# A change to a kernel

A Trainium2 kernel in raw Bass. Each change is traced through the code before it is run; then its result is given, and at the end why.

## The inputs

From the reference program:

~~~python
kernel_name = 'mk_macaron_d2_jaxref_r8_ab7d76'
~~~

The reference program's inputs, by name, type and shape:

~~~text
L0_attn_x: float32 [4, 1024, 256]
L0_attn_Wq: float32 [256, 256]
L0_attn_bq: float32 [256]
L0_attn_Wk: float32 [256, 256]
L0_attn_bk: float32 [256]
L0_attn_Wv: float32 [256, 256]
L0_attn_bv: float32 [256]
L0_attn_Wo: float32 [256, 256]
L0_attn_bo: float32 [256]
L0_ffn_w_router: float32 [256, 16]
L0_ffn_we1: float32 [16, 256, 128]
L0_ffn_we3: float32 [16, 256, 128]
L0_ffn_we2: float32 [16, 128, 256]
L0_ffn_ws1: float32 [256, 512]
L0_ffn_ws3: float32 [256, 512]
L0_ffn_ws2: float32 [512, 256]
L1_attn_Wq: float32 [256, 256]
L1_attn_Wk: float32 [256, 256]
L1_attn_Wv: float32 [256, 256]
L1_attn_Wp: float32 [256, 256]
L1_ffn_lut: float32 [16]
L1_ffn_gate_idx: int32 [688, 256]
L1_ffn_up_idx: int32 [688, 256]
L1_ffn_down_idx: int32 [256, 688]
~~~

## The kernel

This version passes the check below. Parts that the changes do not touch are left out, as marked.

~~~python
import concourse.bass as bass
from concourse import mybir
from contextlib import ExitStack
import itertools
ALU = mybir.AluOpType
ACT = mybir.ActivationFunctionType
AX = mybir.AxisListType
F32 = mybir.dt.float32
F32R = mybir.dt.float32r
BF16 = mybir.dt.bfloat16
I32 = mybir.dt.int32
P = 128
TOK = 4096
D = 256
KD = D // P
TILE = 512
SUB = TILE // P
TILES = TOK // TILE
# ... lines 19 to 21 left out
def wait_alone(engine, sem, value, passed):
    engine.wait_ge(sem, value)
    engine.sem_inc(passed, 1)
HEADS = 16
HD = D // HEADS
SEQ = 1024
BATCH = TOK // SEQ
QT = SEQ // P
VW = 32
BIG = -1e30
QUAD = P // VW
QUADS = HEADS // QUAD
SPLIT = 3
# ... lines 35 to 66 left out
def project_phase(nc, name, x_in, w_qkv, b_qkv, q_dram, k_dram, v_sb, consts, combine=None, lookup=None):
# ... lines 68 to 71 left out
    NQ = 4 * TILES
    with ExitStack() as ctx:
        def sb(n, shape, dt=F32):
            return ctx.enter_context(nc.sbuf_tensor(f"{name}_{n}", shape, dt))
# ... lines 76 to 78 left out
        def sem(n):
            sems.append(ctx.enter_context(nc.semaphore(f"{name}_{n}")))
            return sems[-1]
        w_raw = sb("w_raw", [P, 3, KD, D])
        w_hi = sb("w_hi", [P, 3, KD, D], F32R)
        w_lo = sb("w_lo", [P, 3, KD, D], F32R)
# ... lines 85 to 96 left out
        if biased:
            b_col = sb("b_col", [P, 4])
# ... lines 99 to 108 left out
        b_loaded = sem("b_loaded")
        w_hi_ready = sem("w_hi_ready")
# ... lines 111 to 169 left out
        v_v = v_sb[:, :].rearrange("p (b h k w) -> p b h k w", b=BATCH, h=HEADS, k=QT)
        def x_complete(engine, t):
            engine.wait_ge(x_loaded[t % RX], 16 * (t // RX + 1))
            if combine:
# ... lines 174 to 179 stand in the diff
                def load_x(t):
                    if t >= RX:
                        if combine:
                            sp.wait_ge(x_stored[t % RX], 16 * (t // RX))
                        sp.wait_ge(xn_ready, t - RX + 1)
                    sp.dma_start(x_sb[:, t % RX, :, :], x_in_v[t, :, :, :]).then_inc(x_loaded[t % RX], 16)
# ... lines 186 to 205 left out
                load_x(0)
                for n, w in enumerate(w_qkv):
                    sp.dma_start(w_raw[:, n, :, :], w.rearrange("(k p) o -> p k o", p=P)).then_inc(w_loaded, 16)
                if lookup:
                    sp.dma_start(lut_row[:, :], lut.rearrange("(a n) -> a n", a=1).to_broadcast([P, LUT])).then_inc(lut_loaded, 16)
                    load_idx(0)
                for t in range(1, RX):
# ... lines 213 to 220 stand in the diff
                    for c in range(1, CHUNKS - 1):
                        load_idx(c)
                for t in range(TILES):
# ... lines 224 to 228 left out
                    for m in range(4):
                        dram = (q_dram, k_dram)[m // 2]
                        rows = slice((m % 2) * P, (m % 2 + 1) * P)
                        sp.wait_ge(parts_ready, t * 4 + m + 1)
                        sp.dma_start(dram[t // 2, :, rows, (t % 2) * TILE:(t % 2 + 1) * TILE].rearrange("l r t -> r l t"),
# ... lines 234 to 247 left out
            def _(pool):
                def rstd_of(n):
# ... lines 250 to 258 left out
                    pool.tensor_tensor(shift[:, b, :], minus[:, :], rstd[:, b, :], ALU.mult).then_inc(shift_ready, 1)
# ... lines 260 to 272 left out
                pool.memset(pads[:, :, HD:VW], 0.0).then_inc(ones_ready, 1)
                pool.wait_ge(ones_ready, 1)
                pool.memset(pads[:, :, HD], 1.0).then_inc(ones_ready, 1)
                pool.wait_ge(ones_ready, 2)
            @block.tensor
            def _(pe):
# ... lines 279 to 290 left out
                def project(t, m):
                    if t:
                        pe.wait_ge(rest_ready, (t - 1) * 4 + m + 1)
                    n, cols = m // 2, slice((m % 2) * P, (m % 2 + 1) * P)
                    pairs = []
# ... lines 296 to 298 left out
                    chain(qk_ps[:, m, :], pairs).then_inc(qk_full, 1)
                def values(t, half):
                    if t:
                        pe.wait_ge(v_ready, (t - 1) * 2 + half + 1)
                    for s in range(2):
                        toks = slice((2 * half + s) * P, (2 * half + s + 1) * P)
                        pairs = []
# ... lines 306 to 353 left out
            def _(act):
# ... lines 355 to 363 left out
                def second(t, m):
                    act.wait_ge(rest_ready, 4 * t + m + 1)
                    act.activation(parts[:, t % 2, m, 1, :], rest[:, m % 2, :], ACT.Copy).then_inc(second_ready, 1)
# ... lines 367 to 372 left out
                def normalise(n):
                    act.wait_ge(shift_ready, n + 1)
                    if n >= 2:
                        act.wait_ge(t_full, KD * (n - 2) + KD)
                    for s in range(SUB):
                        last = act.activation(xn[:, n % 2, s, :], x_sb[:, n % RX, s, :], ACT.Identity, bias=shift[:, n % 2, s:s + 1],
                                              scale=rstd[:, n % 2, s:s + 1])
                    last.then_inc(xn_ready, 1)
                def x_hi(n, kd):
                    act.wait_ge(t_full, KD * n + kd + 1)
                    act.activation(xT_hi[:, n % 2, kd, :], t_ps[:, (KD * n + kd) % TB, :], ACT.Copy).then_inc(xh_ready, 1)
                def read_idx(c):
                    act.wait_ge(idx_loaded[idx_slot(c)], 48 if c == CHUNKS - 1 else 48 * (c + 1))
                    act.activation(idx_b[:, c * 3 * D:(c + 1) * 3 * D], idx_int[:, idx_slot(c), :], ACT.Copy).then_inc(idx_ready, 1)
                def copy_found(piece):
                    act.wait_ge(mask_used, (piece + 1) * LUT)
                    if piece >= 2:
                        act.wait_ge(found_stored[piece % 2], 16 * (piece // 2))
# ... lines 391 to 399 stand in the diff
                        read_idx(c)
                    copy_found(0)
                normalise(0)
# ... lines 403 to 406 left out
                if not combine:
                    normalise(1)
# ... lines 409 to 434 left out
            def _(dve):
# ... lines 436 to 438 left out
                def find_moments(n):
# ... lines 440 to 450 left out
                    dve.tensor_scalar(minus[:, :], moments[:, :, 0], -1.0, None, ALU.mult).then_inc(minus_ready, 1)
                def x_lo(n, kd):
                    dve.wait_ge(xh_ready, KD * n + kd + 1)
                    dve.tensor_tensor(xT_lo[:, n % 2, kd, :], t_ps[:, (KD * n + kd) % TB, :], xT_hi[:, n % 2, kd, :].bitcast(F32),
                                      ALU.subtract).then_inc(t_free, 1)
                def take_first(t, m):
# ... lines 457 to 460 left out
                    if biased:
                        dve.scalar_tensor_tensor(out=rest[:, m % 2, :], in0=qk_ps[:, m, :], scalar=b_col[:, m:m + 1], in1=one,
                                                 op0=ALU.add, op1=ALU.subtract).then_inc(rest_ready, 1)
                    else:
                        dve.tensor_tensor(rest[:, m % 2, :], qk_ps[:, m, :], one, ALU.subtract).then_inc(rest_ready, 1)
# ... lines 466 to 481 left out
                if lookup:
# ... lines 483 to 485 left out
                    for l in range(1, SPLIT):
                        dve.wait_ge(lut_step, 2 * l - 1)
                        dve.tensor_tensor(lut_rest[:, l - 1, :], lut_rest[:, l - 2, :] if l > 1 else lut_row[:, :], lut_part[:, l - 1, :],
                                          ALU.subtract).then_inc(lut_step, 1)
                        dve.wait_ge(lut_step, 2 * l)
                        dve.tensor_copy(lut_part[:, l, :], lut_rest[:, l - 1, :]).then_inc(lut_step, 1)
                    dve.wait_ge(lut_step, 2 * SPLIT - 1)
                    for k in range(0, LUT, 4):
                        wide = [P, 4, SPLIT, P]
                        dve.tensor_tensor(diag[:, k:k + 4, :, :], identb[:, :].unsqueeze(1).unsqueeze(1).to_broadcast(wide),
                                          lut_part[:, :, k:k + 4].rearrange("p l k -> p k l").unsqueeze(3).to_broadcast(wide),
# ... lines 497 to 503 stand in the diff
                        for quarter in range(4):
                            masks(half, quarter)
# ... lines 506 to 508 left out
                if biased:
                    dve.memset(ones[:, :].bitcast(F32), 1.0)
                    dve.wait_ge(bv_hi_ready, 1)
                    dve.tensor_tensor(bv_parts[:, 1, :], bv_row[:, :], bv_parts[:, 0, :].bitcast(F32), ALU.subtract)\
# ... lines 513 to 568 left out
def score_banks(quads, banks):
    last = [0] * banks
    units, turns = [], []
    at = use = 0
    def place(width):
        nonlocal at, use
        if at + width > banks:
            at = 0
# ... lines 577 to 579 left out
        at = (at + width) % banks
# ... lines 581 to 589 left out
INVERT_AFTER = (15, 19)
ROUND_AFTER = {3: 0, 15: 1, 40: 2}
PROJECT_AFTER = {17: 0, 23: 1, 29: 2, 35: 3, 41: 4}
def heads_phase(nc, name, q_dram, k_dram, v_sb, o_dram, inv_dram, x_in, x_out, w_o, b_o, consts):
    identb = consts["identb"]
    R = 3
    NQ = BATCH * QUADS
    UNITS = QUAD * QT
    PIECES = QUAD * len(STEPS)
    S = len(STEPS)
    NB = 3
# ... lines 601 to 607 stand in the diff
    scale = float(HD) ** -0.5
# ... lines 609 to 616 stand in the diff
        return TURN_AT[m][1] + 1
    def quad_over(n):
        return unit_over(UNITS * (n + 1) - 1)
    def masks_until(G):
        n, s = divmod(G, S)
        return n * len(DIAGONAL) + sum(d <= s for d in DIAGONAL)
    with ExitStack() as ctx:
        def sb(n, shape, dt=F32):
            return ctx.enter_context(nc.sbuf_tensor(f"{name}_{n}", shape, dt))
# ... lines 626 to 628 left out
        def sem(n):
            sems.append(ctx.enter_context(nc.semaphore(f"{name}_{n}")))
            return sems[-1]
        q_st = sb("q_st", [P, R, QUAD, SEQ], BF16)
        k_st = sb("k_st", [P, R, QUAD, SEQ], BF16)
        row_max = sb("row_max", [P, 2, UNITS])
        max_rest = sb("max_rest", [P, 2, UNITS])
        max_parts = sb("max_parts", [P, 2, SPLIT * UNITS], BF16)
        turned = sb("turned", [P, 2, P], BF16)
        causal = sb("causal", [P, SEQ], BF16)
        masked_s = sb("masked_s", [P, 4, SEQ], BF16)
        probs = sb("probs", [P, NR, QUAD, TILE])
        oT = sb("oT", [P, 2, TILE])
        w_raw = sb("w_raw", [P, KD, D])
        w_hi = sb("w_hi", [P, KD, D], F32R)
# ... lines 644 to 651 stand in the diff
        s_ps = ps("s_ps", [P, SB, TILE])
        st_ps = ps("st_ps", [P, NB, TILE])
        o_ps = ps("o_ps", [P, OB, TILE])
        stack_loaded = [sem(f"stack_loaded{r}") for r in range(R)]
        neg_loaded = [sem(f"neg_loaded{r}") for r in range(2)]
        o_stored = [sem(f"o_stored{r}") for r in range(2)]
# ... lines 658 to 668 left out
        o_free = sem("o_free")
        w_loaded = sem("w_loaded")
        b_loaded = sem("b_loaded")
        w_hi_ready = sem("w_hi_ready")
        w_ready = sem("w_ready")
        rows_loaded = [sem(f"rows_loaded{r}") for r in range(2)]
        sums_loaded = [sem(f"sums_loaded{r}") for r in range(2)]
        inv_ready = sem("inv_ready")
        inv_stored = [sem(f"inv_stored{r}") for r in range(2)]
        inv_loaded = [sem(f"inv_loaded{r}") for r in range(RB)]
        early_ready = sem("early_ready")
        late_ready = sem("late_ready")
        hi_ready = sem("hi_ready")
        lo_ready = sem("lo_ready")
        x_loaded = [sem(f"x_loaded{t}") for t in range(TILES)]
# ... lines 684 to 690 left out
        def rows_of(t):
            batches = BATCH - 1
            b, half = divmod(t, HALVES)
            at = (b % batches * HEADS * QT * VW) + (HALVES * (b // batches) + half) * KD * TILE
            return v_sb[:, at:at + KD * TILE].rearrange("p (k t) -> p k t", k=KD)
        def x_of(t):
            if t < RX or t == TILES - 1:
                return x_sb[:, t % (TILES - 1), :, :]
# ... lines 699 to 722 stand in the diff
                    sp.dma_start(o_dram[b, quad, :, half * TILE:(half + 1) * TILE], oT[:, half, :]).then_inc(o_stored[half], 16)
                def put_max(m):
# ... lines 725 to 752 stand in the diff
                    sp.dma_start(x_of(t), x_in_v[t, :, :, :]).then_inc(x_loaded[t], 16)
                def store_x(t):
                    sp.wait_ge(y_free, 2 * t + 2)
                    sp.dma_start(x_out_v[t, :, :, :], x_of(t)).then_inc(x_stored if t else x0_stored, 16)
                def output_ahead(n):
                    b, quad = divmod(n, QUADS)
# ... lines 759 to 774 stand in the diff
                if biased:
                    sp.dma_start(b_row[:, :], b_o.rearrange("(a d) -> a d", a=1).to_broadcast([P, D])).then_inc(b_loaded, 16)
                load(2)
                put_max(0)
                for n in range(NQ):
                    if 1 <= n < NQ - 2:
# ... lines 781 to 785 left out
                    if n + 1 < NQ:
                        put_max(n + 1)
                    if n == 0:
# ... lines 789 to 807 stand in the diff
                def split_max(m):
                    p = m % 2
                    part = [max_parts[:, p, l * UNITS:(l + 1) * UNITS] for l in range(SPLIT)]
# ... lines 811 to 815 left out
                    pool.tensor_tensor(max_rest[:, p, :], row_max[:, p, :], part[0], ALU.subtract).then_inc(part_step, 1)
# ... lines 817 to 819 left out
                    pool.tensor_tensor(part[2], max_rest[:, p, :], part[1], ALU.subtract).then_inc(parts_ready, 1)
                def mask(n, s):
                    G = n * S + s
                    pool.wait_ge(exp_done, QUAD * (G + 1))
                    d = probs[:, G % NR, :, 0:P]
                    pool.affine_select(out=d, in_=d, compare_op=ALU.is_ge, fill=0.0, base=0, pattern=[[0, QUAD], [1, P]],
# ... lines 826 to 828 left out
                pool.affine_select(out=causal[:, SEQ - P:], in_=causal[:, SEQ - P:], compare_op=ALU.is_ge, fill=BIG, base=0,
                                   pattern=[[-1, P]], channel_multiplier=1).then_inc(causal_ready, 1)
                pool.wait_ge(causal_ready, 1)
                pool.memset(k_st[DEPTH:ROWS, :, :, :], -1.0).then_inc(ones_ready, 1)
                pool.wait_ge(ones_ready, 1)
                def normalise(t, kd):
                    if kd == 0:
                        pool.wait_ge(rows_loaded[t % 2], 16 * KD * (t // 2 + 1))
                        pool.wait_ge(inv_loaded[t % RB], 16 * KD * (t // RB + 1))
                    rows = rows_of(t)[:, kd, :]
                    pool.tensor_tensor(rows, rows, inv_all[:, t % RB, kd, :], ALU.mult).then_inc(early_ready, 1)
                def add_bias(t):
                    if t == 0:
                        pool.wait_ge(b_loaded, 16)
                    pool.wait_ge(x_loaded[t], 16)
                    xs = x_of(t)
                    pool.tensor_tensor(xs, xs, b_row[:, :].unsqueeze(1).to_broadcast([P, SUB, D]), ALU.add).then_inc(xb_ready, 1)
                split_max(0)
                for n in range(NQ):
                    b, quad = divmod(n, QUADS)
                    for s in DIAGONAL:
                        if s == SUB * 2 and n + 1 < NQ:
# ... lines 851 to 859 left out
            def _(pe):
                def unit(g):
# ... lines 862 to 864 left out
                    if k == 0:
                        pe.wait_ge(stack_loaded[r], LOAD * (n // R + 1))
# ... lines 867 to 875 left out
                def turn_max(m):
                    at, _, over = TURN_AT[m]
# ... lines 878 to 881 left out
                def scores_t(n, s, h):
# ... lines 883 to 887 left out
                    pe.matmul(st_ps[:, v % NB, 0:w], k_st[0:ROWS, n % R, h, j * P:(j + 1) * P],
                              q_st[0:ROWS, n % R, h, first:first + w], start=True, stop=True).then_inc(st_full, 1)
                def times_v(G):
# ... lines 891 to 898 left out
                    else:
                        pe.wait_ge(exp_done, QUAD * (G + 1))
                    for h in range(QUAD):
                        at = ((n * QUAD + h) * QT + j) * VW
                        last = pe.matmul(o_ps[h * VW:(h + 1) * VW, use % OB, TILE - w:TILE], v_sb[:, at:at + VW],
                                         probs[:, G % NR, h, 0:w], start=(j == 0), stop=(s in (SUB - 1, S - 1)))
                    last.then_inc(pv_done, 1)
                def project(u):
                    t, half = divmod(u, 2)
# ... lines 908 to 924 stand in the diff
                pe.wait_ge(ones_ready, 1)
                for n in range(NQ):
                    pe.wait_ge(neg_loaded[n % 2], 16 * (n // 2 + 1))
                    due = 0
                    for s in range(S):
                        for h in range(QUAD):
                            scores_t(n, s, h)
                            p = s * QUAD + h
                            while due < PACE[p]:
                                g = (n + 1) * UNITS + LEAD + due
                                if g < NQ * UNITS:
# ... lines 936 to 941 left out
                            if n == NQ - 1 and p in PROJECT_AFTER:
                                project(PROJECT_AFTER[p])
                for G in range((NQ - 1) * S + max(VALUES_AFTER.values()) + 1, NQ * S):
# ... lines 945 to 948 left out
            def _(act):
                def copy_out(n, half):
                    act.wait_ge(pv_done, n * S + (SUB if half == 0 else S))
# ... lines 952 to 962 stand in the diff
                    for s, (half, j) in enumerate(STEPS):
                        G = n * S + s
# ... lines 965 to 967 left out
                        for h in range(QUAD):
                            v = G * QUAD + h
# ... lines 970 to 972 left out
                            if s * QUAD + h == COPY_AFTER[0] and n > 0:
                                copy_out(n - 1, 1)
# ... lines 975 to 985 stand in the diff
                    at = TURN_AT[m][0]
                    dve.wait_ge(s_full, turn_over(m))
# ... lines 988 to 1007 stand in the diff
                        dve.wait_ge(xb_ready, t + 1)
                    else:
                        dve.wait_ge(x_loaded[t], 16)
                    for half in range(2):
                        u = 2 * t + half
                        dve.wait_ge(y_full, u + 1)
                        xs = x_of(t)[:, 2 * half:2 * half + 2, :]
                        dve.tensor_tensor(xs, xs, s_ps[:, u % SB, :].rearrange("p (s d) -> p s d", s=2), ALU.add).then_inc(y_free, 1)
                s_banks = s_ps[:, :, :].rearrange("p b t -> p (b t)")
                dve.wait_ge(causal_ready, 1)
                for g in range(NQ * UNITS):
                    n, k = divmod(g, UNITS)
                    h, i = k // QT, QUERY_ORDER[k % QT]
                    (at, use, _), w = UNIT_AT[g], (i + 1) * P
# ... lines 1022 to 1024 left out
                    dve.tensor_tensor_reduce(out=masked_s[:, use % 4, 0:w], in0=s_banks[:, at * TILE:at * TILE + w], in1=causal[:, SEQ - w:SEQ],
# ... lines 1026 to 1028 left out
                        copy_turn(n - 1)
                    b, quad = divmod(n, QUADS)
                    if n == 2 and k == 0:
# ... lines 1032 to 1050 stand in the diff
            def _(sp):
                for s in sems:
                    sp.sem_clear(s)
def make_constants(nc, ctx):
    def sb(n, shape, dt=F32):
        return ctx.enter_context(nc.sbuf_tensor(n, shape, dt))
# ... lines 1057 to 1075 left out
def route_phase(nc, name, x_in, x_mid, xs_dram, slot_dram, w_router, experts, shared, w_hi, w_lo, rows_at, cw_at, tiles, consts, soft):
# ... lines 1077 to 1079 left out
    NC = ws1.shape[1] // P
    HB = 2
    RX = 4
    RAW = 3
# ... lines 1084 to 1089 left out
    with ExitStack() as ctx:
        def sb(n, shape, dt=F32):
            return ctx.enter_context(nc.sbuf_tensor(f"{name}_{n}", shape, dt))
# ... lines 1093 to 1095 left out
        def sem(n):
            sems.append(ctx.enter_context(nc.semaphore(f"{name}_{n}")))
            return sems[-1]
        s_hi = sb("s_hi", [P, NC, 3 * D], F32R)
        s_lo = sb("s_lo", [P, NC, 3 * D], F32R)
        w_raw = sb("w_raw", [P, RAW, 3 * D])
# ... lines 1102 to 1142 left out
        count = sb("count", [P, E])
# ... lines 1144 to 1164 left out
        w_hi_ready = sem("w_hi_ready")
# ... lines 1166 to 1207 left out
        def weight_parts(c, raw):
            gate_up = raw[:, 0:2 * D].rearrange("p (k m h) -> p m k h", k=KD, m=2)
            if c < NC:
                cols = slice(c * P, (c + 1) * P)
# ... lines 1212 to 1221 left out
        with nc.Block() as block:
            @block.sync
            def _(sp):
                def load_x(n):
                    if n >= RX:
                        sp.wait_ge(x_stored[n % RX], 16 * (n // RX))
                    sp.dma_start(x_sb[:, n % RX, :, :], x_in_v[n, :, :, :]).then_inc(x_loaded[n % RX], 16)
# ... lines 1229 to 1256 left out
                for k in range(2):
                    sp.dma_start(slot_dram[k, :].rearrange("(c p) -> p c", p=P), slot_tab[:, k, :],
                                 allow_slow_non_contiguous=True).then_inc(slots_stored, 16)
# ... lines 1260 to 1309 left out
            def _(pe):
# ... lines 1311 to 1322 left out
                def logits(n):
# ... lines 1324 to 1326 left out
                    for s in range(SUB):
                        toks = slice(s * P, (s + 1) * P)
                        pairs = [(part[:, n % 2, kd, toks], wr[:, kd, :, :].rearrange("p l e -> p (l e)"))
# ... lines 1330 to 1332 left out
                def ranks(n):
                    pe.wait_ge(chosen_ready, n + 1)
                    for s in range(SUB):
                        pairs = [(earlier[:, :], chosen[:, n % 2, s, :]), (ones[:, :], carry[:, n % 2, :])]
# ... lines 1337 to 1339 left out
                def gate_up(g):
# ... lines 1341 to 1347 left out
                    for m, (out, full) in enumerate(((g_ps, g_full), (u_ps, u_full))):
                        pairs = []
                        for kd in range(KD):
                            cols = slice((2 * kd + m) * P, (2 * kd + m + 1) * P)
                            pairs += [(s_hi[:, c, cols], xT_hi[:, t % 2, kd, :]), (s_hi[:, c, cols], xT_lo[:, t % 2, kd, :]),
                                      (s_lo[:, c, cols], xT_hi[:, t % 2, kd, :])]
                        chain(out[:, g % 2, :], pairs, True, True).then_inc(full, 1)
                def down(g):
# ... lines 1356 to 1360 left out
                    for m in range(KD):
                        cols = slice(2 * D + m * P, 2 * D + (m + 1) * P)
# ... lines 1363 to 1401 left out
            def _(act):
                def split_hi(c):
                    act.wait_ge(raw_loaded[c % RAW], raw_full(c))
                    act.activation(split_of(c)[0], w_raw[:, c % RAW, :], ACT.Copy).then_inc(w_hi_ready, 1)
# ... lines 1406 to 1445 left out
            def _(dve):
# ... lines 1447 to 1457 left out
                def normalise(n):
                    dve.wait_ge(rstd_ready, n + 1)
                    if n >= RX:
                        dve.wait_ge(scattered[n % RX], SCATTERED * (n // RX))
                    for s in range(SUB):
                        last = dve.tensor_scalar(xn[:, n % RX, s, :], x_sb[:, n % RX, s, :], moments[:, s, 0:1], rstd[:, s:s + 1],
                                                 ALU.subtract, ALU.mult)
                    last.then_inc(xn_ready, 1)
# ... lines 1466 to 1504 left out
                def locate(n):
                    b = n % 2
                    rows = slice(n * SUB, (n + 1) * SUB)
# ... lines 1508 to 1650 left out
def expert_phase(nc, name, xs_dram, ys_dram, slot_dram, w_hi, w_lo, rows_at, tiles, consts, soft):
# ... lines 1652 to 1655 left out
    RH = 3
    PE_ENGINE, SP_ENGINE = mybir.EngineType.PE, mybir.EngineType.SP
    with ExitStack() as ctx:
        def sb(n, shape, dt=F32):
            return ctx.enter_context(nc.sbuf_tensor(f"{name}_{n}", shape, dt))
# ... lines 1661 to 1663 left out
        def sem(n):
            sems.append(ctx.enter_context(nc.semaphore(f"{name}_{n}")))
            return sems[-1]
# ... lines 1667 to 1697 left out
        with nc.Block() as block:
            @block.sync
            def _(sp):
                for s in range(SLOTS):
                    if s % BATCHED == 0:
                        _, rows = nc.values_load_multi_w_load_instructions(
# ... lines 1704 to 1843 left out
def moe_phase(nc, name, x_in, x_mid, xs_dram, ys_dram, slot_dram, rows_at, cw_at, w_router, we1, we3, we2, ws1, ws3, ws2, consts, soft):
    with nc.sbuf_tensor(f"{name}_tiles", [P, E], F32) as tiles:
        with nc.sbuf_tensor(f"{name}_w_hi", [P, E, 3 * D], F32R) as w_hi:
            with nc.sbuf_tensor(f"{name}_w_lo", [P, E, 3 * D], F32R) as w_lo:
# ... lines 1848 to 1850 left out
def lut_phase(nc, name, x_in, x_out, w_dram, inter, consts, combine=None):
    ident, eps, neg_half = consts["ident"], consts["eps"], consts["neg_half"]
    NC = -(-inter // P)
# ... lines 1854 to 1857 left out
    RAW = 3
# ... lines 1859 to 1863 left out
        def sb(n, shape, dt=F32):
            return ctx.enter_context(nc.sbuf_tensor(f"{name}_{n}", shape, dt))
# ... lines 1866 to 1868 left out
        def sem(n):
            sems.append(ctx.enter_context(nc.semaphore(f"{name}_{n}")))
            return sems[-1]
        w_hi = sb("w_hi", [P, NC, 3 * D], F32R)
        w_lo = sb("w_lo", [P, NC, 3 * D], F32R)
        w_raw = sb("w_raw", [P, NC, 3 * D])
# ... lines 1875 to 1896 left out
        w_hi_ready = sem("w_hi_ready")
# ... lines 1898 to 1925 left out
        def rows_of(c):
            return slice(0, P) if c < FULL else lower
# ... lines 1928 to 1930 left out
                def load_x(n):
                    if n >= RX:
                        sp.wait_ge(x_stored[n % RX], 16 * (n // RX))
                    sp.dma_start(x_sb[:, n % RX, :, :], x_in_v[n, :, :, :]).then_inc(x_loaded[n % RX], 16)
# ... lines 1935 to 2044 left out
                def normalise(n):
                    act.wait_ge(shift_ready, n + 1)
                    if n >= 2:
                        act.wait_ge(t_full, TURN["x", n - 2, 1] + 1)
                    for s in range(SUB):
                        last = act.activation(xn[:, n % 2, s, :], x_sb[:, n % RX, s, :], ACT.Identity, bias=shift[:, n % 2, s:s + 1],
                                              scale=rstd[:, n % 2, s:s + 1])
                    last.then_inc(xn_ready, 1)
# ... lines 2053 to 2182 left out
def attention_phase(nc, name, x_in, x_out, q_dram, k_dram, o_dram, inv_dram, w_qkv, b_qkv, w_o, b_o, consts, combine=None, lookup=None):
    with nc.sbuf_tensor(f"{name}_v_sb", [P, BATCH * HEADS * QT * VW], F32) as v_sb:
        project_phase(nc, f"{name}_proj", x_in, w_qkv, b_qkv, q_dram, k_dram, v_sb, consts, combine, lookup)
        heads_phase(nc, f"{name}_heads", q_dram, k_dram, v_sb, o_dram, inv_dram, combine[0] if combine else x_in, x_out, w_o, b_o, consts)
def macaron(nc, t, out):
# ... lines 2188 to 2193 left out
    q_dram = dram("q_dram", [BATCH, SPLIT, D, SEQ], BF16)
    k_dram = dram("k_dram", [BATCH, SPLIT, D, SEQ], BF16)
    o_dram = dram("o_dram", [BATCH, QUADS, P, SEQ])
    inv_dram = dram("inv_dram", [TILES, HEADS, TILE])
# ... lines 2198 to 2203 left out
    with ExitStack() as ctx:
# ... lines 2205 to 2208 left out
        rows_at = ctx.enter_context(nc.sbuf_tensor("rows_at", [P, TILES * SUB, TOP_K], I32))
# ... lines 2210 to 2233 left out
        name, _, turned = entry.partition(" ")
# ... lines 2235 to 2246 left out
~~~

## The check

Each version is built for the chip and then run in the instruction-level simulator with its race detector on. The run must end, and the outputs must be finite and agree with the reference within bounds. A version can fail by a data race, a semaphore race, a deadlock, NaN or inf, wrong values, a read of memory that it has not written, or a refusal by the build. The simulator fills memory that was never written with NaN and refuses most reads of bytes that still belong to an earlier tile. The race detector takes semaphore waits and drains, with what follows from them, as order. Queue order serves between TensorE's matmuls and transposes, except in the row-tile case below; on another engine it does not order a compute instruction's write after an earlier compute instruction's read, whatever the distance. It also counts as data races, when nothing orders them, two engines on one PSUM bank and 32-partition quadrant, reads included; two matmuls from different row tiles of one tiling mode into one bank and quadrant; and two Pool instructions in which different Q7 cores both read or both write the same 16 partitions, the cores being counted from each operand's start partition. A wait on an engine's compute instruction covers its earlier compute instructions. Most reads of SBUF or PSUM bytes last written under another tensor's name are refused, padding included.

## Change 1, to the kernel above

~~~diff
--- before.py
+++ after.py
@@ -174,6 +174,10 @@
                 engine.wait_ge(y_used, SUB * (t + 1))
         def idx_slot(c):
             return 1 if c == CHUNKS - 1 else 0
+        def in_order(w, n):
+            return w[:, n, :, :].rearrange("p k (m d h) -> p (k m) d h", d=HD, h=HEADS // KD) if n < 2 else w[:, n, :, :]
+        def by_dim(w, n):
+            return w[:, n, :, :].rearrange("p k (m h d) -> p (k m) d h", d=HD, h=HEADS // KD) if n < 2 else w[:, n, :, :]
         with nc.Block() as block:
             @block.sync
             def _(sp):
@@ -213,8 +217,9 @@
                     load_x(t)
                 if biased:
                     for n in range(2):
-                        sp.dma_start(b_col[:, 2 * n:2 * n + 2], b_qkv[n].rearrange("(m p) -> p m", p=P),
-                                     allow_slow_non_contiguous=True).then_inc(b_loaded, 16)
+                        for m in range(KD):
+                            some = b_qkv[n][m * P:(m + 1) * P].rearrange("(h d) -> d h", d=HD)
+                            sp.dma_start(b_col[:, 2 * n + m:2 * n + m + 1], some, allow_slow_non_contiguous=True).then_inc(b_loaded, 16)
                     sp.dma_start(bv_row[:, :], b_qkv[2].rearrange("(a d) -> a d", a=1)).then_inc(b_loaded, 16)
                 if lookup:
                     load_idx(CHUNKS - 1)
@@ -391,9 +396,9 @@
                     act.activation(found[:, piece % 2, :], w_ps[:, :], ACT.Copy).then_inc(found_ready, 1)
                 for n in range(3):
                     act.wait_ge(w_loaded, 48)
-                    act.activation(w_hi[:, n, :, :], w_raw[:, n, :, :], ACT.Copy).then_inc(w_hi_ready, 1)
+                    act.activation(in_order(w_hi, n), by_dim(w_raw, n), ACT.Copy).then_inc(w_hi_ready, 1)
                 if biased:
-                    act.wait_ge(b_loaded, 48)
+                    act.wait_ge(b_loaded, 80)
                     act.activation(bv_parts[:, 0, :], bv_row[:, :], ACT.Copy).then_inc(bv_hi_ready, 1)
                 if lookup:
                     for c in range(CHUNKS):
@@ -497,7 +502,7 @@
                                           ALU.mult).then_inc(diag_ready, 1)
                 for n in range(3):
                     dve.wait_ge(w_hi_ready, n + 1)
-                    dve.tensor_tensor(w_lo[:, n, :, :], w_raw[:, n, :, :], w_hi[:, n, :, :].bitcast(F32), ALU.subtract)\
+                    dve.tensor_tensor(in_order(w_lo, n), by_dim(w_raw, n), in_order(w_hi, n).bitcast(F32), ALU.subtract)\
                         .then_inc(w_ready, 1)
                 for half in range(2):
                     if lookup:
@@ -601,7 +606,7 @@
     NR = 4
     DEPTH = 6 * HD
     ROWS = DEPTH + SPLIT
-    LOAD = 12 * 16
+    LOAD = 2 * SPLIT * 16
     SB, OB = 4, 1
     UNIT_AT, TURN_AT = score_banks(NQ, SB)
     DIAGONAL = [s for s, (half, j) in enumerate(STEPS) if j * P >= half * TILE]
@@ -609,8 +614,9 @@
     biased = b_o is not None
     RB, RX, RS = 2, 3, 4
     HALVES = SEQ // TILE
-    SUMS = P // HEADS
+    SUMS = P * KD // HEADS
     EARLY = TILES - HALVES
+    LATE = [(EARLY, 0), (EARLY + 1, 0), (EARLY, 1), (EARLY + 1, 1)]
     def unit_over(g):
         return UNIT_AT[g][1] + 1
     def turn_over(m):
@@ -644,8 +650,8 @@
         w_lo = sb("w_lo", [P, KD, D], F32R)
         b_row = sb("b_row", [P, D])
         x_sb = sb("x_sb", [P, RX, SUB, D])
-        sums = sb("sums", [P, RS, TILE // SUMS])
-        inv = sb("inv", [P, RS, TILE // SUMS])
+        sums = sb("sums", [P, RS, KD, TILE // SUMS])
+        inv = sb("inv", [P, RS, KD, TILE // SUMS])
         inv_all = sb("inv_all", [P, RB, KD, TILE])
         rows_hi = sb("rows_hi", [P, 2, KD, TILE], F32R)
         rows_lo = sb("rows_lo", [P, 2, KD, TILE], F32R)
@@ -699,24 +705,37 @@
             b, half = divmod(t - RX, HALVES)
             at = (b + 1) * HEADS * QT * VW + (HALVES + half) * KD * TILE
             return v_sb[:, at:at + SUB * D].rearrange("p (s d) -> p s d", s=SUB)
-        def rows_complete(engine, t):
+        def rows_complete(engine, t, kd):
             if t < EARLY:
-                engine.wait_ge(early_ready, KD * t + KD)
+                engine.wait_ge(early_ready, KD * t + kd + 1)
             else:
-                engine.wait_ge(late_ready, KD * (t - EARLY) + KD)
+                engine.wait_ge(late_ready, LATE.index((t, kd)) + 1)
+        def inverted(t, kd):
+            return KD * t + kd + 1 if t < EARLY else KD * EARLY + LATE.index((t, kd)) + 1
+        def put_inverses(engine, t, kd):
+            engine.wait_ge(inv_ready, inverted(t, kd))
+            some = inv_dram[t, kd * HEADS // KD:(kd + 1) * HEADS // KD, :]
+            engine.dma_start(some.rearrange("h (a c) -> (h a) c", a=SUMS), inv[:, t % RS, kd, :]).then_inc(inv_stored[t % 2], 16)
+        def spread_inverses(engine, t, kd):
+            engine.wait_ge(inv_stored[t % 2], 16 * (KD * (t // 2) + kd + 1))
+            if t >= RB:
+                rows_complete(engine, t - RB, KD - 1)
+            some = inv_dram[t, kd * HEADS // KD:(kd + 1) * HEADS // KD, :]
+            engine.dma_start(inv_all[:, t % RB, kd, :], some.unsqueeze(1).to_broadcast([HEADS // KD, HD, TILE]))\
+                  .then_inc(inv_loaded[t % RB], 16)
         with nc.Block() as block:
             @block.sync
             def _(sp):
                 def load(n):
                     b, quad = divmod(n, QUADS)
                     r = n % R
-                    rows = slice(quad * QUAD * HD, (quad + 1) * QUAD * HD)
-                    q_v = [q_dram[b, l, rows, :].rearrange("(h d) t -> d h t", d=HD) for l in range(SPLIT)]
-                    k_v = [k_dram[b, l, rows, :].rearrange("(h d) t -> d h t", d=HD) for l in range(SPLIT)]
-                    for at, (ql, kl) in enumerate(((0, 0), (1, 0), (2, 0), (0, 1), (1, 1), (0, 2))):
-                        to = slice(at * HD, (at + 1) * HD)
-                        sp.dma_start(q_st[to, r, :, :], q_v[ql]).then_inc(stack_loaded[r], 16)
-                        sp.dma_start(k_st[to, r, :, :], k_v[kl]).then_inc(stack_loaded[r], 16)
+                    rows = slice(quad // 2 * P, (quad // 2 + 1) * P)
+                    q_v, k_v = (x[b, :, rows, :].rearrange("l (d q h) t -> l d q (h t)", d=HD, h=QUAD)[:, :, quad % 2, :] for x in (q_dram, k_dram))
+                    for l in range(SPLIT):
+                        at, count = sum(SPLIT - m for m in range(l)), SPLIT - l
+                        to = slice(at * HD, (at + count) * HD)
+                        sp.dma_start(q_st[to, r, :, :], q_v[0:count]).then_inc(stack_loaded[r], 16)
+                        sp.dma_start(k_st[to, r, :, :], k_v[l:l + 1].to_broadcast([count, HD, QUAD * SEQ])).then_inc(stack_loaded[r], 16)
                 def store(n, half):
                     b, quad = divmod(n, QUADS)
                     sp.wait_ge(o_free, 2 * n + half + 1)
@@ -725,28 +744,15 @@
                     sp.wait_ge(s_free, turn_over(m))
                     sp.dma_start(q_st[DEPTH:ROWS, m % R, :, :].rearrange("l h t -> l (h t)"),
                                  turned[0:SPLIT * UNITS, m % 2, :]).then_inc(neg_loaded[m % 2], 16)
-                def load_rows(t):
+                def load_rows(t, kd):
                     b, half = divmod(t, HALVES)
-                    sp.wait_ge(o_stored[half], 16 * QUADS * (b + 1))
+                    sp.wait_ge(o_stored[half], 16 * (QUADS * b + QUADS // KD * (kd + 1)))
                     cols = slice(half * TILE, (half + 1) * TILE)
-                    heads = o_dram[b, :, :, cols].rearrange("c (h w) t -> (c h) w t", w=VW)
                     if t >= RS:
-                        sp.wait_ge(inv_ready, t - RS + 1)
-                    sp.dma_start(sums[:, t % RS, :], heads[:, HD, :].rearrange("h (a c) -> h a c", a=SUMS)).then_inc(sums_loaded[t % 2], 16)
-                    for kd in range(KD):
-                        some = o_dram[b, 2 * kd:2 * kd + 2, :, cols].rearrange("c (h w) t -> (c h) w t", w=VW)
-                        sp.dma_start(rows_of(t)[:, kd, :], some[:, 0:HD, :]).then_inc(rows_loaded[t % 2], 16)
-                def store_inv(t):
-                    sp.wait_ge(inv_ready, t + 1)
-                    sp.dma_start(inv_dram[t, :, :].rearrange("h (a c) -> (h a) c", a=SUMS), inv[:, t % RS, :]).then_inc(inv_stored[t % 2], 16)
-                def load_inv(t):
-                    sp.wait_ge(inv_stored[t % 2], 16 * (t // 2 + 1))
-                    if t >= RB:
-                        rows_complete(sp, t - RB)
-                    for kd in range(KD):
-                        some = inv_dram[t, kd * HEADS // KD:(kd + 1) * HEADS // KD, :]
-                        sp.dma_start(inv_all[:, t % RB, kd, :], some.unsqueeze(1).to_broadcast([HEADS // KD, HD, TILE]))\
-                            .then_inc(inv_loaded[t % RB], 16)
+                        sp.wait_ge(inv_ready, inverted(t - RS, kd))
+                    some = o_dram[b, 2 * kd:2 * kd + 2, :, cols].rearrange("c (h w) t -> (c h) w t", w=VW)
+                    sp.dma_start(sums[:, t % RS, kd, :], some[:, HD, :].rearrange("h (a c) -> h a c", a=SUMS)).then_inc(sums_loaded[t % 2], 16)
+                    sp.dma_start(rows_of(t)[:, kd, :], some[:, 0:HD, :]).then_inc(rows_loaded[t % 2], 16)
                 def load_x(t):
                     if t == TILES - 1:
                         sp.wait_ge(x0_stored, 16)
@@ -759,16 +765,22 @@
                     t = (b - 1) * HALVES
                     if b > 0:
                         if quad == 0:
-                            load_rows(t)
-                            load_rows(t + 1)
+                            for kd in range(KD):
+                                load_rows(t, kd)
+                                load_rows(t + 1, kd)
                             if b > 1:
                                 load_x(RX + t - HALVES)
                                 load_x(RX + t - HALVES + 1)
                         elif quad == 1:
-                            store_inv(t)
-                            store_inv(t + 1)
-                            load_inv(t)
-                            load_inv(t + 1)
+                            for u in (t, t + 1):
+                                for kd in range(KD):
+                                    put_inverses(sp, u, kd)
+                            for u in (t, t + 1):
+                                for kd in range(KD):
+                                    spread_inverses(sp, u, kd)
+                    if n == NQ - 2:
+                        load_rows(EARLY, 0)
+                        load_rows(EARLY + 1, 0)
                 load(0)
                 load(1)
                 sp.dma_start(w_raw[:, :, :], w_o.rearrange("(k p) o -> p k o", p=P)).then_inc(w_loaded, 16)
@@ -789,19 +801,18 @@
                         for t in range(RX):
                             load_x(t)
                     output_ahead(n)
-                load_rows(EARLY)
+                    if n == NQ - 1:
+                        for t in (EARLY, EARLY + 1):
+                            put_inverses(sp, t, 0)
+                        for t in (EARLY, EARLY + 1):
+                            spread_inverses(sp, t, 0)
+                load_rows(EARLY, 1)
                 store_x(0)
-                store_inv(EARLY)
-                load_inv(EARLY)
+                load_x(TILES - 1)
                 store(NQ - 1, 1)
-                load_rows(EARLY + 1)
+                load_rows(EARLY + 1, 1)
                 for t in range(1, TILES):
                     store_x(t)
-                    if t == 1:
-                        load_x(TILES - 1)
-                    elif t == 2:
-                        store_inv(EARLY + 1)
-                        load_inv(EARLY + 1)
                 sp.wait_ge(x_stored, 16 * (TILES - 1))
             @block.gpsimd
             def _(pool):
@@ -908,17 +919,19 @@
                     if u == 0:
                         pe.wait_ge(w_ready, 1)
                         pe.wait_ge(s_free, turn_over(NQ - 1))
-                    pe.wait_ge(lo_ready, t + 1)
+                    pe.wait_ge(lo_ready, KD * t + (1 if t == TILES - 1 else KD))
                     if u >= SB:
                         pe.wait_ge(y_free, u - SB + 1)
-                    for s in range(2):
-                        toks = slice((2 * half + s) * P, (2 * half + s + 1) * P)
-                        pairs = []
-                        for kd in range(KD):
-                            pairs += [(rows_hi[:, t % 2, kd, toks], w_hi[:, kd, :]), (rows_hi[:, t % 2, kd, toks], w_lo[:, kd, :]),
-                                      (rows_lo[:, t % 2, kd, toks], w_hi[:, kd, :])]
-                        for n, (a, b) in enumerate(pairs):
-                            last = pe.matmul(s_ps[:, u % SB, s * D:(s + 1) * D], a, b, start=(n == 0), stop=(n == len(pairs) - 1))
+                    for kd in range(KD):
+                        if t == TILES - 1 and kd == 1:
+                            pe.wait_ge(lo_ready, KD * TILES)
+                        for s in range(2):
+                            toks = slice((2 * half + s) * P, (2 * half + s + 1) * P)
+                            pairs = [(rows_hi[:, t % 2, kd, toks], w_hi[:, kd, :]), (rows_hi[:, t % 2, kd, toks], w_lo[:, kd, :]),
+                                     (rows_lo[:, t % 2, kd, toks], w_hi[:, kd, :])]
+                            for n, (a, b) in enumerate(pairs):
+                                last = pe.matmul(s_ps[:, u % SB, s * D:(s + 1) * D], a, b, start=(kd == 0 and n == 0),
+                                                 stop=(kd == KD - 1 and n == len(pairs) - 1))
                     last.then_inc(y_full, 1)
                 for g in range(UNITS + LEAD):
                     unit(g)
@@ -952,11 +965,11 @@
                     if n > 0:
                         act.wait_ge(o_stored[half], 16 * n)
                     act.activation(oT[:, half, :], o_ps[:, (2 * n + half) % OB, :], ACT.Copy).then_inc(o_free, 1)
-                def round_rows(t):
+                def round_rows(t, kd):
                     if t >= 2:
                         act.wait_ge(y_full, 2 * t - 2)
-                    rows_complete(act, t)
-                    act.activation(rows_hi[:, t % 2, :, :], rows_of(t), ACT.Copy).then_inc(hi_ready, 1)
+                    rows_complete(act, t, kd)
+                    act.activation(rows_hi[:, t % 2, kd, :], rows_of(t)[:, kd, :], ACT.Copy).then_inc(hi_ready, 1)
                 act.wait_ge(w_loaded, 16)
                 act.activation(w_hi[:, :, :], w_raw[:, :, :], ACT.Copy).then_inc(w_hi_ready, 1)
                 for n in range(NQ):
@@ -975,11 +988,19 @@
                             if s * QUAD + h == COPY_AFTER[1]:
                                 copy_out(n, 0)
                             if n == NQ - 1 and s * QUAD + h in ROUND_AFTER:
-                                round_rows(ROUND_AFTER[s * QUAD + h])
-                round_rows(len(ROUND_AFTER))
+                                for kd in range(KD):
+                                    round_rows(ROUND_AFTER[s * QUAD + h], kd)
                 copy_out(NQ - 1, 1)
-                for t in range(len(ROUND_AFTER) + 1, TILES):
-                    round_rows(t)
+                for t in range(len(ROUND_AFTER), TILES - 1):
+                    if t == EARLY - 2:
+                        put_inverses(act, EARLY, 1)
+                        spread_inverses(act, EARLY, 1)
+                    for kd in range(KD):
+                        round_rows(t, kd)
+                round_rows(TILES - 1, 0)
+                put_inverses(act, TILES - 1, 1)
+                spread_inverses(act, TILES - 1, 1)
+                round_rows(TILES - 1, 1)
             @block.vector
             def _(dve):
                 def copy_turn(m):
@@ -988,20 +1009,19 @@
                     if m >= 2:
                         dve.wait_ge(neg_loaded[m % 2], 16 * (m // 2))
                     dve.tensor_copy(turned[0:SPLIT * UNITS, m % 2, :], s_ps[0:SPLIT * UNITS, at, 0:P]).then_inc(s_free, 1)
-                def invert(t):
-                    dve.wait_ge(sums_loaded[t % 2], 16 * (t // 2 + 1))
+                def invert(t, kd):
+                    dve.wait_ge(sums_loaded[t % 2], 16 * (KD * (t // 2) + kd + 1))
                     if t >= RS:
-                        dve.wait_ge(inv_stored[t % 2], 16 * ((t - RS) // 2 + 1))
-                    dve.reciprocal(inv[:, t % RS, :], sums[:, t % RS, :]).then_inc(inv_ready, 1)
-                def normalise(t):
-                    dve.wait_ge(rows_loaded[t % 2], 16 * KD * (t // 2 + 1))
-                    dve.wait_ge(inv_loaded[t % RB], 16 * KD * (t // RB + 1))
-                    for kd in range(KD):
-                        rows = rows_of(t)[:, kd, :]
-                        dve.tensor_tensor(rows, rows, inv_all[:, t % RB, kd, :], ALU.mult).then_inc(late_ready, 1)
-                def split(t):
-                    dve.wait_ge(hi_ready, t + 1)
-                    dve.tensor_tensor(rows_lo[:, t % 2, :, :], rows_of(t), rows_hi[:, t % 2, :, :].bitcast(F32),
+                        dve.wait_ge(inv_stored[t % 2], 16 * (KD * ((t - RS) // 2) + kd + 1))
+                    dve.reciprocal(inv[:, t % RS, kd, :], sums[:, t % RS, kd, :]).then_inc(inv_ready, 1)
+                def normalise(t, kd):
+                    dve.wait_ge(rows_loaded[t % 2], 16 * (KD * (t // 2) + kd + 1))
+                    dve.wait_ge(inv_loaded[t % RB], 16 * (KD * (t // RB) + kd + 1))
+                    rows = rows_of(t)[:, kd, :]
+                    dve.tensor_tensor(rows, rows, inv_all[:, t % RB, kd, :], ALU.mult).then_inc(late_ready, 1)
+                def split(t, kd):
+                    dve.wait_ge(hi_ready, KD * t + kd + 1)
+                    dve.tensor_tensor(rows_lo[:, t % 2, kd, :], rows_of(t)[:, kd, :], rows_hi[:, t % 2, kd, :].bitcast(F32),
                                       ALU.subtract).then_inc(lo_ready, 1)
                 def add_output(t):
                     if biased:
@@ -1032,19 +1052,30 @@
                         dve.wait_ge(w_hi_ready, 1)
                         dve.tensor_tensor(w_lo[:, :, :], w_raw[:, :, :], w_hi[:, :, :].bitcast(F32), ALU.subtract).then_inc(w_ready, 1)
                     if b > 0 and quad == 2 and k in INVERT_AFTER:
-                        invert((b - 1) * HALVES + INVERT_AFTER.index(k))
+                        for kd in range(KD):
+                            invert((b - 1) * HALVES + INVERT_AFTER.index(k), kd)
                 copy_turn(NQ - 1)
+                invert(EARLY, 0)
+                invert(EARLY + 1, 0)
                 for t in range(TILES):
-                    split(t)
-                    if t > 0:
+                    if t == TILES - 1:
+                        split(t, 0)
                         add_output(t - 1)
+                        normalise(t, 1)
+                        split(t, 1)
+                    else:
+                        for kd in range(KD):
+                            split(t, kd)
+                        if t > 0:
+                            add_output(t - 1)
                     if t == 1:
-                        invert(EARLY)
-                    elif t == 3:
-                        normalise(EARLY)
-                        invert(EARLY + 1)
-                    elif t == 5:
-                        normalise(EARLY + 1)
+                        invert(EARLY, 1)
+                    elif t == 2:
+                        normalise(EARLY, 0)
+                        normalise(EARLY + 1, 0)
+                    elif t == 4:
+                        normalise(EARLY, 1)
+                        invert(EARLY + 1, 1)
                 add_output(TILES - 1)
         with nc.Block() as block:
             @block.sync
~~~

### Trace

1. The diff, hunk by hunk.
   - `in_order`/`by_dim`: views of `w_hi`, `w_lo`, `w_raw` for n < 2.
   - `b_col`: four one-column DMAs replace two; `b_loaded` target 48 becomes 80.
   - ACT `w_hi` copy and DVE `w_lo` subtract use the new views.
   - `LOAD` 192 becomes 96; `load(n)` issues six DMAs into `q_st`/`k_st`.
   - `SUMS` 8 becomes 16; `sums`, `inv` gain a KD axis; `LATE` is added.
   - `rows_complete`, `inverted`, `put_inverses`, `spread_inverses`: per (t, kd) counts on `early_ready`, `late_ready`, `inv_ready`, `inv_stored`, `inv_loaded`.
   - `load_rows(t, kd)`: `o_stored`, `sums_loaded`, `rows_loaded`.
   - SP schedule, PE `project`, ACT `round_rows`, DVE `invert`/`normalise`/`split`: all by kd.

2. Weight views. `"p k (m d h) -> p (k m) d h"` with d=16, h=8 gives m=2. Output column m·128+d·8+h takes source column m·128+h·16+d. The k step is 256 and the m step 128, so (k m) merges to four steps of 128. That leaves three free dims, as in the `diag` write. `w_lo` uses the same order on all three operands. Projected q and k rows thus come out as d·8+h inside each 128-row half, and v (n=2) is untouched.

3. Bias. The source `"(h d) -> d h"` is [16, 8], filling 128 partitions at d·8+h, which matches step 2. Column 2n+m is what `b_col[:, m:m + 1]` reads for project index m. DMAs: 4 + 1 = 5, times 16 = 80, so the wait covers all. DVE passes `bv_hi_ready`, which follows ACT's wait for 80, so the `b_col` read is covered too if the unshown lines of `take_first` hold no older count.

4. `load(n)`. `rows` is the half `quad // 2`; row = d·8+q·4+h with q = `quad % 2`, and h, t merge to 4096 contiguous elements. For l=0, at=0, count=3: q parts 0, 1, 2 against k part 0. For l=1, at=3: q 0, 1 against k 1. For l=2, at=5: q 0 against k 2. This is the old list of six pairs. Rows 0 to 95 are filled, and six DMAs give 96 = `LOAD`. Destination [48, 4, 1024] and source [3, 16, 4096] hold equal counts, a pairing of the kind `put_max` already uses ([3, 4096] from [96, 128]).

5. `sums` shapes. Eight heads by a=16 make 128 partitions of 32 values. `inv_dram[t, 8·kd:8·(kd+1), :]` as `"h (a c) -> (h a) c"` is [128, 32]. Bytes per partition are unchanged: 2·32 in place of 64.

6. `inv_ready` order. DVE runs `invert` for t=0..5, kd 0 then 1, giving counts 1..12; then (6,0), (7,0), (6,1), (7,1) give 13..16. `inverted` returns the same. `late_ready` comes from `normalise` in the order (6,0), (7,0) at t=2, (6,1) at t=4, (7,1) at t=7, which equals `LATE`.

7. Is the partial `o_stored` wait sound? `load_rows(0, 0)` waits 16·2 on `o_stored[0]`. `copy_out(n, half)` waits `o_stored[half]` ≥ 16·n before it rewrites `oT`, and `store` waits for that copy. One store per half is therefore in flight at a time, and the count names its DMAs uniquely.

8. Does the same hold for `sums_loaded`? At n=4 (b=1, quad 0) SP runs load_rows (0,0), (1,0), (0,1), (1,1). The DMAs of (0,0) and (0,1) both do `.then_inc(sums_loaded[t % 2], 16)` on `sums_loaded[0]`. Between them SP waits only on `o_stored[...]`: 32 then 64 for half 0. The `inv_ready` wait needs t ≥ 4. Neither waits for the first sums DMA, so both can be in flight.
   At n=6, k=15, DVE runs `invert(0, 0)`, whose only wait is `sums_loaded[0]` ≥ 16·(0+0+1) = 16. Thirty-two increments may be coming from two open DMAs. The Trainium skill's DMA page says that a wait for 16·(k+1) can pass before DMA k has fully landed, because the next DMA's early completions fill the count, and that DMAs through one queue are not ordered in completion. So 16 can be met by (0,1) alone or by a mixture, while `sums[:, 0, 0, :]` is still arriving. The old code had one sums DMA per t and waited for all of them.

9. Does another wait close this? DVE's waits at n=6 in the printed lines concern scores, `neg_loaded` and `causal_ready`, none following from the sums DMA. SP's `put_inverses(sp, 0, 0)` at n=5 waits on `inv_ready`, which comes after the invert. Nothing closes it. The next trips, t=2 (wait 48 with 64 coming) and t=4 (wait 80 with 96 coming), are alike.

10. `inv_stored` shows the same form. `put_inverses(sp, 0, 0)` and `(sp, 0, 1)` are issued with only `inv_ready` waits between, both adding 16 to `inv_stored[0]`. `spread_inverses(sp, 0, 0)` then waits for 16, which either can meet, and reads `inv_dram[0, 0:8]`.

11. Late tiles differ. `load_rows(6, 1)` follows SP's `put_inverses(sp, 6, 0)`, whose wait for 13 comes after `invert(6, 0)` has passed its own wait, so there the counts stay separate. Pool's early `normalise` waits for the full KD counts of `rows_loaded` and `inv_loaded`.

12. PE and the tail. `project` opens on kd=0, n=0 and closes on kd=1. The two s column ranges in one bank now have both groups open at once: s=1's start matmul comes between s=0's kd=0 and kd=1 matmuls. The Trainium skill's PSUM page says `first_mm` clears the written bits of the whole 2 KiB bank in the quadrants. s=0 occupies columns 0–255 and s=1 256–511 of the same bank, so s=0's kd=1 matmul would overwrite its partial sum. That is a second fault, giving wrong values on a chip, and it comes only in the output projection, which starts at n=15.

13. Weighing. The first fault met is the count of 16 on `sums_loaded[0]` at n=6, present on every schedule as a wait that two DMAs' increments can meet; `inv_stored[0]` follows. The bank's lost partial sums come later, at n=15. The forecast is a semaphore race reported first, with wrong values as the next possibility.

Verdict before the run: it fails with a semaphore race (chance of passing: 3 in 100).

### Result

The version failed with a semaphore race.

~~~text
SemaphoreRace: DVE (I-24390) waits for semaphore $167 attn0_heads_sums_loaded0 >= 16, which can be met by SP (I-17240) (incremented it to 16) and also by SP (I-17246) (incremented it to 32): on hardware the wait may pass after either.
~~~

## Trying a fix

Step 8 found it: I-17240 and I-17246 are the sums DMAs of (0,0) and (0,1), and DVE's 16 is `invert(0, 0)`. Step 10's `inv_stored` matches; `rows_loaded` and `inv_loaded` carry the same slip. Step 12's interleaved PSUM groups need mending too.

~~~diff
--- before.py
+++ after.py
@@ -715,4 +715,6 @@
         def put_inverses(engine, t, kd):
             engine.wait_ge(inv_ready, inverted(t, kd))
+            if t >= 2 or kd:
+                engine.wait_ge(inv_stored[t % 2], 16 * (KD * (t // 2) + kd))
             some = inv_dram[t, kd * HEADS // KD:(kd + 1) * HEADS // KD, :]
             engine.dma_start(some.rearrange("h (a c) -> (h a) c", a=SUMS), inv[:, t % RS, kd, :]).then_inc(inv_stored[t % 2], 16)
@@ -721,4 +723,6 @@
             if t >= RB:
                 rows_complete(engine, t - RB, KD - 1)
+            if t >= RB or kd:
+                engine.wait_ge(inv_loaded[t % RB], 16 * (KD * (t // RB) + kd))
             some = inv_dram[t, kd * HEADS // KD:(kd + 1) * HEADS // KD, :]
             engine.dma_start(inv_all[:, t % RB, kd, :], some.unsqueeze(1).to_broadcast([HEADS // KD, HD, TILE]))\
@@ -751,4 +755,7 @@
                     if t >= RS:
                         sp.wait_ge(inv_ready, inverted(t - RS, kd))
+                    if t >= 2 or kd:
+                        sp.wait_ge(sums_loaded[t % 2], 16 * (KD * (t // 2) + kd))
+                        sp.wait_ge(rows_loaded[t % 2], 16 * (KD * (t // 2) + kd))
                     some = o_dram[b, 2 * kd:2 * kd + 2, :, cols].rearrange("c (h w) t -> (c h) w t", w=VW)
                     sp.dma_start(sums[:, t % RS, kd, :], some[:, HD, :].rearrange("h (a c) -> h a c", a=SUMS)).then_inc(sums_loaded[t % 2], 16)
@@ -923,9 +930,9 @@
                     if u >= SB:
                         pe.wait_ge(y_free, u - SB + 1)
-                    for kd in range(KD):
-                        if t == TILES - 1 and kd == 1:
-                            pe.wait_ge(lo_ready, KD * TILES)
-                        for s in range(2):
-                            toks = slice((2 * half + s) * P, (2 * half + s + 1) * P)
+                    for s in range(2):
+                        toks = slice((2 * half + s) * P, (2 * half + s + 1) * P)
+                        for kd in range(KD):
+                            if t == TILES - 1 and s == 0 and kd == 1:
+                                pe.wait_ge(lo_ready, KD * TILES)
                             pairs = [(rows_hi[:, t % 2, kd, toks], w_hi[:, kd, :]), (rows_hi[:, t % 2, kd, toks], w_lo[:, kd, :]),
                                      (rows_lo[:, t % 2, kd, toks], w_hi[:, kd, :])]
~~~

Each new DMA on these semaphores now follows a wait for every earlier increment, so each per-kd count names one set of DMAs. The awaited DMAs come first in each issuing order, so the waits should add no cycle. Closing one column group before opening the next saves the partial sums. What remains is unseen: Pool's place for `normalise`, on which SP's earlier late-tile waits rest, and any older `b_loaded` count. Chance of passing: 77 in 100.

The patched version passed the check.

The run confirms that no semaphore race or wrong value is left in the simulator; the patched version was not run on a chip. The patch cures the shared counts. It gives up the overlap of DMAs sharing a semaphore, and the last tile's `s = 1` products of kd 0 now follow the wait for kd 1. The `project` hunk was not tested alone. The doubts about Pool and `b_loaded` concerned left-out lines.

## Why change 1 failed

A wait for 16·(k+1) names a DMA only if every increment that it does not count is ordered after that wait or after the increments that it counted. Before the change each tile had one `sums` DMA, and tile 2's came only after SP's `store_inv(0)` had waited for tile 0's inversion.

A chip is exposed too: the Trainium skill's DMA page states that when two DMAs in flight share a semaphore, the later one's early completions can fill the count, and it reports stale reads on trn2.

The trace in hindsight. The forecast was right, by the right cause. Steps 8 and 9 decided it: two open DMAs, a wait for 16, and no other wait that follows from the first. Recounted: 16 of 32 at t=0, 48 of 64 at t=2, 80 of 96 at t=4; `b_loaded` 5·16 = 80; `LOAD` 6·16 = 96.

Step 11 holds for `sums_loaded` but is too wide for late tiles as a whole. SP issues `load_rows(6, 1)` without any wait that follows from `normalise(6, 0)`, so both row DMAs could be open on `rows_loaded[0]` when `normalise(6, 0)` waits for 112 of 128. ACT's `spread_inverses(act, EARLY, 1)` stood likewise beside SP's for kd 0 on `inv_loaded[0]`. The patched version orders both pairs.

Step 3 rested in part on left-out lines of `take_first`, and said so. The patched version keeps the layout, bias and `load` lines as they were, and they passed the check. Step 12's second fault is not what the failing run reported. The patched version mends it together with the counts, so no run shows what the check would have said of it by itself.

To carry over. When one DMA per tile is split into several on the same semaphore, check for each intermediate count whether a later DMA's increment can be issued before that wait has passed and before the DMAs that it counts have landed.
